# A change to a kernel

A Trainium2 kernel in Tile for eight cores. Each change is traced through the code before it is run; then its result is given, and at the end why.

## The inputs

From the reference program:

~~~python
kernel_name = 'mk_recurrent_d1_jaxref_r8_0b3c7f'
~~~

The reference program's inputs, by name, type and shape, before any split over the cores:

~~~text
L0_attn_hidden_states: bfloat16 [2, 1024, 512]
L0_attn_Wq: bfloat16 [4096, 512]
L0_attn_Wk: bfloat16 [1024, 512]
L0_attn_Wv: bfloat16 [1024, 512]
L0_attn_Wo: bfloat16 [512, 4096]
L0_attn_Wg: bfloat16 [4096, 512]
L0_attn_Win: bfloat16 [32, 512]
L0_attn_dt_bias: bfloat16 [32]
L0_attn_A_log_bias: bfloat16 [32]
L0_attn_gnorm_w: bfloat16 [128]
L0_ffn_gate: bfloat16 [8, 16]
L0_ffn_kernel: bfloat16 [512, 512]
L0_ffn_bias: bfloat16 [512]
L0_ffn_lora_A: bfloat16 [16, 32, 512]
L0_ffn_lora_B: bfloat16 [16, 512, 32]
L0_ffn_lora_A_shared: bfloat16 [32, 512]
L0_ffn_lora_B_shared: bfloat16 [512, 32]
~~~

## The kernel

This version passes the check below.

~~~python
import numpy as np
import ml_dtypes
from concourse import bass, mybir
BF = mybir.dt.bfloat16
F32 = mybir.dt.float32
F16 = mybir.dt.float16
ACT = mybir.ActivationFunctionType
ALU = mybir.AluOpType
ALL = ("core_a", "core_b", "hbm")
GROUPS = [list(range(8))]
def input_shard_spec():
    return {
        "L0_attn_Wq": (ALL, None),
        "L0_attn_Wk": (ALL, None),
        "L0_attn_Wv": (ALL, None),
        "L0_attn_Wg": (ALL, None),
        "L0_attn_Win": (ALL, None),
        "L0_attn_Wo": (None, ALL),
        "L0_attn_dt_bias": (ALL,),
        "L0_attn_A_log_bias": (ALL,),
        "L0_ffn_kernel": (None, ALL),
        "L0_ffn_bias": (ALL,),
        "L0_ffn_lora_B": (None, ALL, None),
        "L0_ffn_lora_B_shared": (ALL, None),
    }
def bf(a):
    return np.asarray(a, np.float32).astype(ml_dtypes.bfloat16)
def rope_tables():
    inv = 1.0 / 10000.0 ** (np.arange(0, 128, 2, dtype=np.float32) / 128)
    ang = np.arange(1024, dtype=np.float32)[:, None] * inv
    cos = np.concatenate([np.cos(ang)] * 2, -1).T
    sin = np.concatenate([-np.sin(ang), np.sin(ang)], -1).T
    return np.ascontiguousarray(cos), np.ascontiguousarray(sin)
def kernel(tc, ins, outs):
    from contextlib import ExitStack
    with ExitStack() as es:
        build(tc, {k: v for k, v in ins.items()}, outs[0], es)
PIECES = [(0, 4), (4, 4), (8, 4), (12, 2), (14, 1), (15, 1)]
def build(tc, ins, out, es):
    nc = tc.nc
    V, A, P, T, S = nc.vector, nc.scalar, nc.gpsimd, nc.tensor, nc.sync
    g = {k[3:]: v for k, v in ins.items()}
    x = g["attn_hidden_states"]
    pid = nc.sync.partition_id()
    ii = np.arange(128)
    cos_np, sin_np = rope_tables()
    c_id = nc.inline_tensor(bf(np.eye(128)), "c_id")
    c_tri = nc.inline_tensor((ii[:, None] <= ii[None, :]).astype(np.float32), "c_tri")
    c_trs = nc.inline_tensor((ii[:, None] > ii[None, :]).astype(np.float32), "c_trs")
    c_neg = nc.inline_tensor(bf(np.where(ii[:, None] > ii[None, :], -1e30, 0.0)), "c_neg")
    c_cos = nc.inline_tensor(cos_np, "c_cos")
    c_sin = nc.inline_tensor(sin_np, "c_sin")
    rr0 = np.zeros((128, 4, 128), np.float32)
    ll0 = np.zeros((128, 2, 128), np.float32)
    ll0[0:3] = 1.0
    for r in range(3, 23):
        rr0[r, (r - 3) % 4] = 1.0
    for r in range(1, 64):
        ll0[22 + r, 0, r] = 1.0
        ll0[22 + r, 1, 64 + r] = 1.0
        for half in range(2):
            rr0[22 + r, :, 64 * half : 64 * half + r] = -1e30
    ll0[86, 0, 64:] = 1.0
    rr0[86, :, 0:64] = -1e30
    c_rr = nc.inline_tensor(bf(rr0.reshape(128, 512)), "c_rr")
    c_ll = nc.inline_tensor(bf(ll0.reshape(128, 256)), "c_ll")
    sel = np.zeros((16, 4, 128), np.float32)
    for kt in range(4):
        for p in range(128):
            sel[4 * kt + p // 32, kt, p] = 1.0
    c_sel = nc.inline_tensor(bf(sel.reshape(16, 512)), "c_sel")
    dl = (ii[:, None] % 32 == np.arange(32)[None, :]).astype(np.float32)
    c_dl = nc.inline_tensor(bf(dl), "c_dl")
    const = es.enter_context(tc.tile_pool(name="const", bufs=1))
    work = es.enter_context(tc.tile_pool(name="work", bufs=2))
    ps = es.enter_context(tc.tile_pool(name="ps", bufs=1, space=bass.MemoryType.PSUM))
    dram = es.enter_context(tc.tile_pool(name="dram", bufs=1, space=bass.MemoryType.DRAM))
    def ct(shape, dt, name, tag=None, bufs=1):
        return const.tile(shape, dt, name=name, tag=tag or name, bufs=bufs)
    def wt(shape, dt, name, bufs=2):
        return work.tile(shape, dt, name=name, tag=name, bufs=bufs)
    def pt(tag, shape=(128, 512), dt=F32):
        if tag == "pa":
            rot[0] += 1
            tag = f"pa{rot[0] % 4}"
        return ps.tile(list(shape), dt, name=tag, tag=tag, bufs=1)
    rot = [0]
    early = ["pa", "pa", "psY", "pa", "pa"]
    turn = [0]
    def pe(shape=(128, 512), dt=F32):
        if not early:
            return pt("pa", shape, dt)
        turn[0] += 1
        return pt(early[turn[0] % len(early)], shape, dt)
    def load(eng, name, src, shape, dt=BF, tag=None, bufs=1):
        t = ct(shape, dt, name, tag, bufs)
        eng.dma_start(out=t[:], in_=src)
        return t
    ET = mybir.EngineType
    es.enter_context(tc.manual_schedule(engines={ET.PE, ET.Activation, ET.DVE, ET.Pool, ET.SP}))
    xt = ct([128, 2, 512], BF, "xt")
    for b in range(2):
        S.dma_start(out=xt[:, b, :], in_=x[b, bass.ds(pid * 128, 128), :])
    ident = load(A, "ident", c_id[:, :], [128, 128])
    win_n = load(A, "win_n", g["attn_Win"][:, :], [4, 512])
    al_b = load(A, "al_b", g["attn_A_log_bias"][None, :].broadcast_to((128, 4)), [128, 4])
    wk_n = load(A, "wk_n", g["attn_Wk"][:, :], [128, 512])
    dtb_b = load(A, "dtb_b", g["attn_dt_bias"][None, :].broadcast_to((128, 4)), [128, 4])
    wq_n = load(S, "wq_n", g["attn_Wq"].rearrange("(h p) k -> p h k", p=128), [128, 4, 512], tag="t4", bufs=4)
    cosT = ct([128, 1024], F32, "cosT")
    sinT = ct([128, 1024], F32, "sinT")
    S.dma_start(out=cosT[0:64, 0:512], in_=c_cos[0:64, 0:512])
    S.dma_start(out=sinT[0:64, 0:512], in_=c_sin[0:64, 0:512])
    wv_n = load(S, "wv_n", g["attn_Wv"][:, :], [128, 512])
    rrc = load(S, "rrc", c_rr[:, :].rearrange("r (h i) -> r h i", h=4), [128, 4, 128])
    llc = load(S, "llc", c_ll[:, :].rearrange("r (s j) -> r s j", s=2), [128, 2, 128])
    A.add_instruction(mybir.InstLoadActFuncSet(act_func_set_id=6, name=nc.get_next_instruction_name(), engine=ET.Activation))
    mhalf = ct([128, 4], F32, "mhalf")
    V.memset(mhalf[:], -0.5)
    ones_f = ct([128, 128], F32, "ones_f")
    V.memset(ones_f[:], 1.0)
    ones_b = ct([128, 1], BF, "ones_b")
    V.memset(ones_b[:], 1.0)
    LL = ct([128, 2, 16, 128], BF, "LL")
    RR = ct([128, 2, 4, 8, 128], BF, "RR")
    idh = ct([128, 128], F16, "idh")
    V.tensor_copy(out=idh[:], in_=ident[:])
    wqT = ct([128, 4, 512], BF, "wqT")
    wgT = ct([128, 4, 512], BF, "wgT")
    wkT = ct([128, 4, 128], BF, "wkT")
    wvT = ct([128, 4, 128], BF, "wvT")
    wiT = ct([128, 4, 4], BF, "wiT")
    woT = ct([128, 4, 512], BF, "woT")
    def tr_small(dst, src_w):
        tp = pt("pa", (128, 512), BF)
        for k in range(4):
            T.transpose(out=tp[:, k * 128 : (k + 1) * 128], in_=src_w[:, k * 128 : (k + 1) * 128], identity=ident[:])
        A.copy(out=dst[:].rearrange("p k d -> p (k d)"), in_=tp[:])
    def tr_big(dst, src_w, k, eng):
        tp = pe((128, 512), BF)
        for h in range(4):
            T.transpose(out=tp[:, h * 128 : (h + 1) * 128], in_=src_w[:, h, k * 128 : (k + 1) * 128], identity=ident[:])
        (A.copy if eng is A else V.tensor_copy)(out=dst[:, k, :], in_=tp[:])
    xna = [ct([128, 8, 4, 128], F16, f"xna{b}") for b in range(2)]
    mine = [ct([128, 4, 128], F16, f"mine{b}") for b in range(2)]
    st = ct([128, 2, 6], F32, "st")
    mv = ct([128, 2, 2], F32, "mv")
    rs = ct([128, 2], F32, "rs")
    xn = ct([128, 2, 512], F16, "xn")
    vr = ct([128, 2], F32, "vr")
    def var(b):
        V.bn_aggr(out=mv[:, b], in_=st[:, b])
        V.tensor_scalar(out=vr[:, b : b + 1], in0=mv[:, b, 1:2], scalar1=1e-5, scalar2=None, op0=ALU.add)
        P.tensor_tensor(out=rs[:, b : b + 1], in0=vr[:, b : b + 1], in1=mhalf[:, 0:1], op=ALU.pow)
    def norm(b):
        V.tensor_scalar(out=xn[:, b], in0=xt[:, b, :], scalar1=mv[:, b, 0:1], scalar2=rs[:, b : b + 1], op0=ALU.subtract, op1=ALU.mult)
        tp = pt("pa", (128, 512), F16)
        for k in range(4):
            T.transpose(out=tp[:, k * 128 : (k + 1) * 128], in_=xn[:, b, k * 128 : (k + 1) * 128], identity=idh[:])
        return tp
    def own(b, tp):
        V.tensor_copy(out=mine[b][:].rearrange("p k t -> p (k t)"), in_=tp[:])
    def spin(n):
        wp = pt("psY")
        for i in range(n):
            T.matmul(out=wp[:], lhsT=ident[:], rhs=wk_n[:], start=True, stop=True)
    with tc.collective(replica_groups=GROUPS, shared_outs=[t[:] for t in xna], sems=2) as cc:
        tp = pt("pa", (128, 4, 4), BF)
        for k in range(4):
            T.transpose(out=tp[:, k, :], in_=win_n[:, k * 128 : (k + 1) * 128], identity=ident[0:4, 0:4])
        A.copy(out=wiT[:], in_=tp[:])
        tr_small(wkT, wk_n)
        V.bn_stats(out=st[:, 0], in_=xt[:, 0, :])
        var(0)
        V.bn_stats(out=st[:, 1], in_=xt[:, 1, :])
        spin(4)
        tp0 = norm(0)
        var(1)
        own(0, tp0)
        expA = ct([128, 4], F32, "expA")
        A.activation(out=expA[:], in_=al_b[:], func=ACT.Exp)
        tr_big(wqT, wq_n, 0, A)
        own(1, norm(1))
        for b in range(2):
            inc = cc.remote_dma_broadcast_einops(xna[b][:], mine[b][:], remote_sem=cc.sems[b], repeat="R p k t -> S p R k t")
            cc.wait_inc(cc.sems[b], inc, acquire=[xna[b][:]])
    P.tensor_copy(out=cosT[64:128, 0:512], in_=cosT[0:64, 0:512])
    P.tensor_scalar(out=sinT[64:128, 0:512], in0=sinT[0:64, 0:512], scalar1=-1.0, scalar2=None, op0=ALU.mult)
    tri = ct([128, 128], F32, "tri")
    V.tensor_copy(out=tri[0:1, 0:1], in_=mine[1][0:1, 0, 0:1])
    S.dma_start(out=tri[:], in_=c_tri[:, :])
    trs = load(S, "trs", c_trs[:, :], [128, 128], F32)
    neg = load(S, "neg", c_neg[:, :], [128, 128])
    gate_t = load(S, "gate_t", g["ffn_gate"].rearrange("s n -> n s"), [16, 8])
    selc = load(S, "selc", c_sel[:, :], [16, 512])
    dlt = load(S, "dlt", c_dl[:, :], [128, 32])
    wg_n = load(S, "wg_n", g["attn_Wg"].rearrange("(h p) k -> p h k", p=128), [128, 4, 512], tag="t4", bufs=4)
    la = load(S, "la", g["ffn_lora_A"].rearrange("n r i -> (n r) i").rearrange("(t p) i -> p t i", p=128), [128, 4, 512], tag="t4", bufs=4)
    lb = load(S, "lb", g["ffn_lora_B"].rearrange("n o r -> o n r"), [64, 16, 32])
    gnw = load(S, "gnw", g["attn_gnorm_w"][:, None], [128, 1])
    wo_n = load(S, "wo_n", g["attn_Wo"].rearrange("(t p) k -> p t k", p=128), [128, 4, 512], tag="t4", bufs=4)
    las = load(S, "las", g["ffn_lora_A_shared"][:, :], [32, 512])
    lbs = load(S, "lbs", g["ffn_lora_B_shared"][:, :], [64, 32])
    kern = load(S, "kern", g["ffn_kernel"].rearrange("(t p) o -> p t o", p=128), [128, 4, 64])
    fb_b = load(S, "fb_b", g["ffn_bias"][None, :].broadcast_to((128, 64)), [128, 64])
    idf = ct([128, 128], F32, "idf")
    V.tensor_copy(out=idf[:], in_=ident[:])
    for k in range(1, 4):
        tr_big(wqT, wq_n, k, V if k == 2 else A)
    tr_small(wvT, wv_n)
    spin(5)
    A.copy(out=LL[:, 0], in_=llc[:, 0, :].unsqueeze(1).broadcast_to((128, 16, 128)))
    for b in range(2):
        V.tensor_copy(out=RR[:, b], in_=rrc[:].unsqueeze(2).broadcast_to((128, 4, 8, 128)))
    P.tensor_copy(out=LL[:, 1], in_=llc[:, 1, :].unsqueeze(1).broadcast_to((128, 16, 128)))
    kT = ct([128, 2, 1024], F16, "kT")
    ktm = ct([128, 2, 8, 128], BF, "ktm")
    vtm = ct([128, 2, 8, 128], BF, "vtm")
    fsl = ct([128, 2, 8, 64], F32, "fsl")
    qT, sg = {}, {}
    def proj(wT, n0, Q):
        b, q = divmod(Q, 2)
        pp = pe()
        for k in range(4):
            T.matmul(out=pp[:], lhsT=wT[:, k, n0 : n0 + 128], rhs=xna[b][:, 4 * q : 4 * q + 4, k, :], start=k == 0, stop=k == 3)
        return pp
    def rope(pp, cos, sin, dst):
        shape = list(pp.shape)
        held = {}
        def post():
            sw = wt([128, 512], F32, "sw", 3)
            flat = pp.rearrange("p n t -> p (n t)")
            A.copy(out=sw[0:64, :], in_=flat[64:128])
            A.copy(out=sw[64:128, :], in_=flat[0:64])
            m1 = wt([128, 512], F32, "m1", 3)
            swv = sw[:].rearrange("p (n t) -> p n t", n=shape[1])
            m1v = m1[:].rearrange("p (n t) -> p n t", n=shape[1])
            V.tensor_tensor(out=m1v, in0=pp, in1=cos.unsqueeze(1).broadcast_to(shape), op=ALU.mult)
            P.tensor_tensor(out=swv, in0=swv, in1=sin.unsqueeze(1).broadcast_to(shape), op=ALU.mult)
            held["x"] = (m1v, swv)
        def add(eng=V):
            m1v, swv = held["x"]
            eng.tensor_tensor(out=dst, in0=m1v, in1=swv, op=ALU.add)
        return post, add
    def do_v(Q):
        b, q = divmod(Q, 2)
        vp = pe((128, 4, 128))
        for j in range(4):
            for k in range(4):
                T.matmul(out=vp[:, j, :], lhsT=xna[b][:, 4 * q + j, k, :], rhs=wvT[:, k, :], start=k == 0, stop=k == 3)
        return (lambda: A.copy(out=vtm[:, b, 4 * q : 4 * q + 4, :], in_=vp[:])), None
    def do_k(Q):
        b, q = divmod(Q, 2)
        ts = slice(512 * q, 512 * q + 512)
        pp = proj(wkT, 0, Q)
        return rope(pp[:].unsqueeze(1), cosT[:, ts], sinT[:, ts], kT[:, b, ts].unsqueeze(1))
    def do_kt(Q):
        b, q = divmod(Q, 2)
        tp = pe((128, 512), F16)
        for j in range(4):
            c = 4 * q + j
            T.transpose(out=tp[:, j * 128 : (j + 1) * 128], in_=kT[:, b, c * 128 : (c + 1) * 128], identity=idh[:])
        return (lambda: A.copy(out=ktm[:, b, 4 * q : 4 * q + 4, :].rearrange("p c d -> p (c d)"), in_=tp[:])), None
    def proj_heads(wT, u):
        b, c = divmod(u, 8)
        pp = pe((128, 4, 128))
        for h in range(4):
            for k in range(4):
                T.matmul(out=pp[:, h, :], lhsT=wT[:, k, 128 * h : 128 * h + 128], rhs=xna[b][:, c, k, :], start=k == 0, stop=k == 3)
        return pp
    def do_q(u):
        c = u % 8
        qT[u] = ct([128, 4, 128], F16, f"qT{u}", tag="qT", bufs=4)
        ts = slice(128 * c, 128 * c + 128)
        return rope(proj_heads(wqT, u)[:], cosT[:, ts], sinT[:, ts], qT[u][:])
    def do_g(u):
        sg[u] = ct([128, 4, 128], BF, f"sg{u}", tag="sg", bufs=3)
        pp = proj_heads(wgT, u)
        def post():
            th = wt([128, 4, 128], BF, "th")
            A.activation(out=th[:], in_=pp[:], func=ACT.Tanh, scale=0.5)
            V.scalar_tensor_tensor(out=sg[u][:], in0=th[:], scalar=1.0, in1=pp[:], op0=ALU.add, op1=ALU.mult)
        return post, None
    def do_ffn(Q):
        b, q = divmod(Q, 2)
        fp = pt("pa", (128, 4, 64))
        for j in range(4):
            c = 4 * q + j
            for k in range(4):
                T.matmul(out=fp[:, j, :], lhsT=xna[b][:, c, k, :], rhs=weff[:, 4 * b + c // 2, k, :], start=k == 0, stop=k == 3)
        def post():
            fpre = wt([128, 4, 64], F32, "fpre", 1)
            V.tensor_tensor(out=fpre[:], in0=fp[:], in1=fb_b[:].unsqueeze(1).broadcast_to((128, 4, 64)), op=ALU.add)
            held["x"] = fpre
        def add():
            fpre = held["x"]
            fth = wt([128, 4, 64], F32, "fth", 1)
            A.activation(out=fth[:], in_=fpre[:], func=ACT.Tanh, scale=0.5)
            V.scalar_tensor_tensor(out=fsl[:, b, 4 * q : 4 * q + 4, :], in0=fth[:], scalar=1.0, in1=fpre[:], op0=ALU.add, op1=ALU.mult)
        held = {}
        return post, add
    state, Sm, qe, D, yps, ysqs, z1s, z2s, rstds, vws, parts, reds, fulls = ({} for _ in range(13))
    dt = ct([128, 2, 4, 8], F32, "dt")
    lnd = ct([128, 2, 4, 8], F32, "lnd")
    gg = ct([128, 2, 4, 8], F32, "gg")
    z = ct([128, 2, 4, 8], F32, "z")
    az = ct([128, 2, 4, 8], F32, "az")
    ggf = gg[:].rearrange("p b h c -> p (b h c)")
    rows = ct([64, 9, 128], BF, "rows")
    r1 = ct([64, 2, 128], F32, "r1")
    dr = dram.tile([9, 64, 128], BF, name="dr", tag="dr")
    egb = [ct([128, 4, 1024], BF, f"egb{b}") for b in range(2)]
    wj = ct([128, 2, 4, 8], F32, "wj")
    dec = ct([128, 2, 4, 8], F32, "dec")
    def do_dt(b):
        dtp = pt("psS", (128, 8, 4))
        for c in range(8):
            for k in range(4):
                T.matmul(out=dtp[:, c, :], lhsT=xna[b][:, c, k, :], rhs=wiT[:, k, :], start=k == 0, stop=k == 3)
        V.tensor_tensor(out=z[:, b], in0=dtp[:].rearrange("p c h -> p h c"), in1=dtb_b[:].unsqueeze(2).broadcast_to((128, 4, 8)), op=ALU.add)
    def chain0(b):
        V.scalar_tensor_tensor(out=az[:, b], in0=z[:, b], scalar=-1.0, in1=z[:, b], op0=ALU.mult, op1=ALU.max)
        A.activation(out=az[:, b], in_=az[:, b], func=ACT.Exp, scale=-1.0)
    def chain1(between):
        A.activation(out=az[:], in_=az[:], func=ACT.Ln, bias=1.0)
        V.scalar_tensor_tensor(out=dt[:], in0=z[:], scalar=0.0, in1=az[:], op0=ALU.max, op1=ALU.add)
        V.tensor_scalar(out=lnd[:], in0=dt[:], scalar1=1e-37, scalar2=None, op0=ALU.max)
        between()
        A.activation(out=lnd[:], in_=lnd[:], func=ACT.Ln)
        for b in range(2):
            V.scalar_tensor_tensor(out=gg[:, b], in0=dt[:, b], scalar=-1.0, in1=expA[:].unsqueeze(2).broadcast_to((128, 4, 8)), op0=ALU.mult, op1=ALU.mult)
    gps = []
    def chain2a():
        gp = pt("psS", (64, 2, 128))
        gps.append(gp)
        T.matmul(out=gp[:, 0, :], lhsT=ggf, rhs=tri[:], start=True, stop=True)
        T.matmul(out=gp[:, 1, :], lhsT=lnd[:].rearrange("p b h c -> p (b h c)"), rhs=idf[:], start=True, stop=True)
    def chain2b():
        gp = gps[0]
        V.tensor_copy(out=rows[:, 0, :], in_=gp[:, 0, :])
        V.tensor_tensor(out=r1[:, 0, :], in0=gp[:, 0, :], in1=rows[:, 0, :], op=ALU.subtract)
        V.tensor_copy(out=rows[:, 1, :], in_=r1[:, 0, :])
        V.tensor_tensor(out=rows[:, 2, :], in0=r1[:, 0, :], in1=rows[:, 1, :], op=ALU.subtract)
        V.tensor_copy(out=rows[:, 6, :], in_=gp[:, 1, :])
        V.tensor_tensor(out=rows[:, 7, :], in0=gp[:, 1, :], in1=rows[:, 6, :], op=ALU.subtract)
        V.tensor_scalar(out=rows[:, 3:6, :], in0=rows[:, 0:3, :], scalar1=-1.0, scalar2=None, op0=ALU.mult)
        S.dma_start(out=dr[0:8].rearrange("s r i -> r s i"), in_=rows[:, 0:8, :])
    def chain2c():
        A.activation(out=rows[:, 8, :], in_=gps[0][:, 0, :], func=ACT.Exp)
        S.dma_start(out=dr[8], in_=rows[:, 8, :])
        load_rows(0)
    def load_rows(b):
        rb = slice(32 * b, 32 * b + 32)
        S.dma_start(out=RR[0:3, b].rearrange("s h c i -> s (h c i)"), in_=dr[0:3, rb].rearrange("s r i -> s (r i)"))
        for half in range(2):
            S.dma_start(
                out=LL[3:23, half, 8 * b : 8 * b + 8].rearrange("r c i -> r (c i)"),
                in_=dr[3:8, rb].rearrange("s (h c) i -> s h (c i)", h=4),
            )
    def load_egb(Q):
        b, q = divmod(Q, 2)
        S.dma_start(
            out=egb[b][:, :, 512 * q : 512 * q + 512],
            in_=dr[8, 32 * b : 32 * b + 32].rearrange("(h c) i -> h (c i)", h=4)[:, 512 * q : 512 * q + 512].unsqueeze(0).broadcast_to((128, 4, 512)),
        )
    def chain3():
        sp = pt("pc", (128, 3, 64))
        T.matmul(out=sp[:, 0, :], lhsT=trs[:], rhs=ggf, start=True, stop=True)
        T.matmul(out=sp[:, 1, :], lhsT=ones_f[:], rhs=ggf, start=True, stop=True)
        T.matmul(out=sp[:, 2, :], lhsT=tri[:], rhs=ggf, start=True, stop=True)
        dp = pt("psD", (128, 4, 128))
        for h in range(4):
            T.matmul(out=dp[:, h, :], lhsT=gg[:, 0, h, 0:1].broadcast_to((128, 128)), rhs=tri[:], start=True, stop=False)
            T.matmul(out=dp[:, h, :], lhsT=ident[:], rhs=neg[:], start=False, stop=True)
        bias = ct([128, 4], F32, "bias")
        V.tensor_tensor(out=bias[:], in0=lnd[:, 0, :, 0], in1=sp[:, 2, 0:32:8], op=ALU.subtract)
        def post():
            D[0] = wt([128, 4, 128], BF, "D")
            for h in range(4):
                A.activation(out=D[0][:, h, :], in_=dp[:, h, :], func=ACT.Exp, bias=bias[:, h : h + 1])
            A.activation(out=wj[:].rearrange("p b h c -> p (b h c)"), in_=sp[:, 0, :], func=ACT.Exp)
            A.activation(out=dec[:].rearrange("p b h c -> p (b h c)"), in_=sp[:, 1, :], func=ACT.Exp)
        return post
    gnf = ct([128, 1], F32, "gnf")
    def do_woT(h):
        if h == 0:
            V.tensor_scalar(out=gnf[:], in0=gnw[:], scalar1=0.5, scalar2=None, op0=ALU.mult)
        tp = pt("pa", (128, 512), BF)
        for o in range(4):
            T.transpose(out=tp[:, o * 128 : (o + 1) * 128], in_=wo_n[:, o, h * 128 : (h + 1) * 128], identity=ident[:])
        if h % 2:
            V.tensor_scalar(out=woT[:, h, :], in0=tp[:], scalar1=gnf[:], scalar2=None, op0=ALU.mult)
        else:
            A.activation(out=woT[:, h, :], in_=tp[:], func=ACT.Copy, scale=gnf[:])
    gts = ct([128, 4, 8], BF, "gts")
    gm = ct([128, 4, 8, 32], BF, "gm")
    lbT = ct([128, 4, 64], BF, "lbT")
    lbsT = ct([32, 64], BF, "lbsT")
    ae = ct([128, 2, 512], BF, "ae")
    be = ct([128, 2, 64], BF, "be")
    base = ct([128, 4, 64], F32, "base")
    weff = ct([128, 8, 4, 64], BF, "weff")
    def ffn1():
        gtp = pt("pa", (128, 4, 8))
        for k in range(4):
            T.matmul(out=gtp[:, k, :], lhsT=selc[:, k * 128 : (k + 1) * 128], rhs=gate_t[:], start=True, stop=True)
        V.tensor_copy(out=gts[:], in_=gtp[:])
        for k in range(4):
            P.tensor_tensor(
                out=gm[:, k], in0=gts[:, k, :].unsqueeze(2).broadcast_to((128, 8, 32)),
                in1=dlt[:].unsqueeze(1).broadcast_to((128, 8, 32)), op=ALU.mult,
            )
    def ffn1b():
        tp = pt("pa", (128, 4, 64), BF)
        for k in range(4):
            T.transpose(out=tp[:, k, :], in_=lb[:].rearrange("o n r -> o (n r)")[:, k * 128 : (k + 1) * 128], identity=ident[0:64, 0:64])
        A.copy(out=lbT[:], in_=tp[:])
        tp = pt("pa", (32, 64), BF)
        T.transpose(out=tp[:], in_=lbs[:], identity=ident[0:64, 0:64])
        A.copy(out=lbsT[:], in_=tp[:])
    def ffn2(m):
        if m < 2:
            pp = pt("pa")
            for k in range(4):
                T.matmul(out=pp[:], lhsT=gm[:, k, 4 * m : 4 * m + 4, :].rearrange("p s r -> p (s r)"), rhs=la[:, k, :], start=k == 0, stop=k == 3)
            A.copy(out=ae[:, m, :], in_=pp[:])
            pp = pt("pa", (128, 64))
            for k in range(4):
                T.matmul(out=pp[:], lhsT=gm[:, k, 4 * m : 4 * m + 4, :].rearrange("p s r -> p (s r)"), rhs=lbT[:, k, :], start=k == 0, stop=k == 3)
            V.tensor_copy(out=be[:, m, :], in_=pp[:])
            return
        pp = pt("pa", (128, 4, 64))
        for k in range(4):
            T.matmul(out=pp[:, k, :], lhsT=las[:, k * 128 : (k + 1) * 128], rhs=lbsT[:], start=True, stop=True)
        V.tensor_tensor(out=base[:], in0=pp[:], in1=kern[:], op=ALU.add)
    def ffn3(s):
        pp = pt("pa", (128, 4, 64))
        r0 = 32 * (s % 4)
        for k in range(4):
            T.matmul(
                out=pp[:, k, :], lhsT=ae[r0 : r0 + 32, s // 4, k * 128 : (k + 1) * 128],
                rhs=be[r0 : r0 + 32, s // 4, :], start=True, stop=True, tile_position=(r0, 0),
            )
        V.tensor_tensor(out=weff[:, s], in0=pp[:], in1=base[:], op=ALU.add)
    def place(u):
        b, c = divmod(u, 8)
        Q, j = divmod(u, 4)
        return b, c, Q, slice(c * 128, (c + 1) * 128), slice(j * 128, (j + 1) * 128)
    def do_d(u):
        b, c, Q, cs, js = place(u)
        dp = pt("psD")
        for half in range(2):
            T.matmul(
                out=dp[:].rearrange("p (s h i) -> p s h i", s=2, h=4)[:, half], lhsT=LL[:, half, u, :],
                rhs=RR[:, b, :, c, 64 * half : 64 * half + 64], start=True, stop=True,
            )
        dps[u] = dp
    dps, sps = {}, {}
    def do_dexp(u):
        dp = dps[u]
        D[u] = wt([128, 4, 128], BF, "D")
        A.activation(
            out=D[u][:].rearrange("p h (s i) -> p s h i", s=2), in_=dp[:].rearrange("p (s h i) -> p s h i", s=2, h=4), func=ACT.Exp
        )
    def do_s(u):
        b, c, Q, cs, js = place(u)
        sp_ = pt("psS")
        T.matmul(out=sp_[:], lhsT=kT[:, b, cs], rhs=qT[u][:], start=True, stop=True)
        sps[u] = sp_
    def do_sm(u):
        sp_ = sps[u]
        Sm[u] = wt([128, 4, 128], BF, "Sm")
        V.tensor_tensor(out=Sm[u][:].rearrange("p h i -> p (h i)"), in0=sp_[:], in1=D[u][:].rearrange("p h i -> p (h i)"), op=ALU.mult)
    def do_qe(u):
        b, c, Q, cs, js = place(u)
        if c > 0:
            qe[u] = wt([128, 4, 128], BF, "qe")
            V.tensor_tensor(out=qe[u][:], in0=qT[u][:], in1=egb[b][:, :, cs], op=ALU.mult)
    def do_y(u):
        b, c, Q, cs, js = place(u)
        yp = yps[u] = pt("psY", (128, 4, 128))
        for h in range(4):
            T.matmul(out=yp[:, h, :], lhsT=vtm[:, b, c, :], rhs=Sm[u][:, h, :], start=True, stop=c == 0)
            if c > 0:
                T.matmul(out=yp[:, h, :], lhsT=state[b, c][:, h, :], rhs=qe[u][:, h, :], start=False, stop=True)
        ysqs[u] = wt([128, 4, 128], BF, "ysq")
        A.activation(out=ysqs[u][:], in_=yp[:], func=ACT.Square)
    def do_z1(u):
        b, c, Q, cs, js = place(u)
        yp = yps[u]
        z1s[u] = wt([128, 4, 128], BF, "z1")
        V.tensor_tensor(out=z1s[u][:], in0=yp[:], in1=sg[u][:], op=ALU.mult)
    def do_vw(u):
        b, c, Q, cs, js = place(u)
        if c < 7:
            vws[u] = wt([128, 4, 128], BF, "vw")
            if u == 0:
                P.tensor_tensor(
                    out=vws[u][:], in0=vtm[:, b, c, :].unsqueeze(1).broadcast_to((128, 4, 128)),
                    in1=wj[:, b, :, c].unsqueeze(2).broadcast_to((128, 4, 128)), op=ALU.mult,
                )
                return
            for h in range(4):
                A.activation(out=vws[u][:, h, :], in_=vtm[:, b, c, :], func=ACT.Copy, scale=wj[:, b, h, c : c + 1])
    sds = {}
    def do_sd(u):
        b, c, Q, cs, js = place(u)
        if 0 < c < 7:
            sds[u] = wt([128, 4, 128], F32, "sd", 2)
            P.tensor_tensor(out=sds[u][:], in0=state[b, c][:], in1=dec[:, b, :, c].unsqueeze(2).broadcast_to((128, 4, 128)), op=ALU.mult)
    cps = {}
    def do_cs(u):
        b, c, Q, cs, js = place(u)
        if c == 7:
            return
        cps[u] = pt("pc", (128, 4, 128))
        T.matmul(out=cps[u][:].rearrange("p h e -> p (h e)"), lhsT=ktm[:, b, c, :], rhs=vws[u][:].rearrange("p h e -> p (h e)"), start=True, stop=True)
    def do_state(u):
        b, c, Q, cs, js = place(u)
        if c == 7:
            return
        new = state[b, c + 1] = wt([128, 4, 128], BF, "state")
        if c == 0:
            A.copy(out=new[:], in_=cps[u][:])
        else:
            V.tensor_tensor(out=new[:], in0=cps[u][:], in1=sds[u][:], op=ALU.add)
    def do_ssq(u):
        ssp = pt("psS", (128, 4))
        for h in range(4):
            T.matmul(out=ssp[:, h : h + 1], lhsT=ysqs[u][:, h, :], rhs=ones_b[:], start=True, stop=True)
        ms = wt([128, 4], F32, "ms")
        V.tensor_scalar(out=ms[:], in0=ssp[:], scalar1=1.0 / 128, scalar2=1e-5, op0=ALU.mult, op1=ALU.add)
        rstds[u] = wt([128, 4], BF, "rstd")
        P.tensor_tensor(out=rstds[u][:], in0=ms[:], in1=mhalf[:], op=ALU.pow)
    def do_rb(u):
        rb = pt("pa", (128, 4, 128))
        for h in range(4):
            T.matmul(out=rb[:, h, :], lhsT=rstds[u][:, h : h + 1].broadcast_to((128, 128)), rhs=ident[:], start=True, stop=True)
        z2s[u] = wt([128, 4, 128], BF, "z2")
        V.tensor_tensor(out=z2s[u][:], in0=rb[:], in1=z1s[u][:], op=ALU.mult)
    def do_wo(u):
        op_ = pt("pa")
        for h in range(4):
            T.matmul(out=op_[:], lhsT=z2s[u][:, h, :], rhs=woT[:, h, :], start=h == 0, stop=h == 3)
        for i, (u0, n) in enumerate(PIECES):
            if u0 <= u < u0 + n:
                if u == u0:
                    parts[i] = ct([128, n, 512], BF, f"part{i}", tag="t4" if n == 4 else f"part{i}", bufs=4 if n == 4 else 1)
                A.copy(out=parts[i][:, u - u0, :], in_=op_[:])
    def open_cc(i, gathers):
        u0, n = PIECES[i]
        reds[i] = wt([128, n, 64], BF, "red", 3)
        for p in gathers:
            big = PIECES[p][1] == 4
            fulls[p] = ct([128, 8, PIECES[p][1], 64], BF, f"full{p}", tag="full" if big else f"full{p}", bufs=2 if big else 1)
        cm = tc.collective(
            replica_groups=GROUPS, shared_outs=[reds[i][:]] + [fulls[p][:] for p in gathers],
            shared_ins=[parts[i][:]], sems=1 + len(gathers),
        )
        cc = cm.__enter__()
        inc = cc.remote_dma_broadcast_einops(
            reds[i][:], parts[i][:], remote_sem=cc.sems[0], reduce="R p u (S f) -> S p u f", op=ALU.add,
        )
        cc.wait_inc(cc.sems[0], inc, acquire=[reds[i][:]], acquire_for_writing=[parts[i][:]])
        return cm, cc
    def do_fin(i):
        u0, n = PIECES[i]
        b, c = divmod(u0, 8)
        t1 = wt([128, n, 64], F32, "t1", 1)
        V.scalar_tensor_tensor(out=t1[:], in0=reds[i][:], scalar=0.5, in1=fsl[:, b, c : c + n, :], op0=ALU.mult, op1=ALU.mult)
        fins[i] = wt([128, n, 64], BF, "fin", 2)
        V.tensor_tensor(out=fins[i][:], in0=t1[:], in1=xres[b][:, c : c + n, :], op=ALU.add)
    def do_ag(cc, i, sem):
        do_fin(i)
        inc = cc.remote_dma_broadcast_einops(fulls[i][:], fins[i][:], remote_sem=cc.sems[sem], repeat="R p u f -> S p R u f")
        cc.wait_inc(cc.sems[sem], inc, acquire=[fulls[i][:]])
    def close_cc(cm):
        cm.__exit__(None, None, None)
    fins = {}
    def do_out(i):
        u0, n = PIECES[i]
        b, c = divmod(u0, 8)
        for u in range(n):
            S.dma_start(
                out=out[b, (c + u) * 128 : (c + u + 1) * 128, :].rearrange("p (r f) -> p r f", r=8),
                in_=fulls[i][:, :, u, :],
            )
    last = {u0 + n - 1: i for i, (u0, n) in enumerate(PIECES)}
    def nothing():
        pass
    def slot_a(u):
        return do_q(u + 2) if u + 2 < 16 else (nothing, None)
    def slot_b(u):
        return do_g(u + 1) if u + 1 < 16 else (nothing, None)
    def slot_c(u):
        Q, j = divmod(u, 4)
        if Q < 3 and j:
            return (do_k, do_v, do_kt)[j - 1](Q + 1)
        if u in (4, 8, 12):
            return do_ffn(Q - 1)
        if u == 13:
            return do_ffn(3)
        return nothing, None
    late = []
    do_dt(0)
    chain0(0)
    kpost, kadd = do_k(0)
    kpost()
    do_dt(1)
    chain0(1)
    q0post, q0add = do_q(0)
    vpost, _ = do_v(0)
    ffn1()
    chain1(vpost)
    kadd()
    q0post()
    chain2a()
    d0post = chain3()
    chain2b()
    q0add()
    ktpost, _ = do_kt(0)
    d0post()
    chain2c()
    for k in range(2):
        tr_big(wgT, wg_n, k, V)
    early.clear()
    do_s(0)
    q1post, q1add = do_q(1)
    do_sm(0)
    V.tensor_tensor(out=wj[:], in0=wj[:], in1=dt[:], op=ALU.mult)
    do_vw(0)
    ktpost()
    for k in range(2, 4):
        tr_big(wgT, wg_n, k, V)
    q1post()
    q1add(P)
    def rest():
        load_egb(0)
        load_rows(1)
        load_egb(1)
        S.dma_start(out=cosT[:, 512:1024], in_=c_cos[:, 512:1024])
        S.dma_start(out=sinT[:, 512:1024], in_=c_sin[:, 512:1024])
        for b in range(2):
            S.dma_start(out=xres[b][:], in_=x[b].rearrange("(c p) k -> p c k", p=128)[:, :, bass.ds(pid * 64, 64)])
        load_egb(2)
        load_egb(3)
    xres = [ct([128, 8, 64], BF, f"xres{b}") for b in range(2)]
    for u in range(16):
        Q, j = divmod(u, 4)
        more = u < 15
        do_y(u)
        do_cs(u)
        if u == 0:
            rest()
            do_g(0)[0]()
        if u < 13:
            post_a, add_a = slot_a(u)
            do_state(u)
            do_z1(u)
            do_ssq(u)
        else:
            post_a, add_a = slot_a(u)
            do_ssq(u)
            do_z1(u)
            do_state(u)
        for add in late:
            add()
        late = []
        if more:
            do_d(u + 1)
        post_a()
        if more:
            do_sd(u + 1)
            do_dexp(u + 1)
            do_vw(u + 1)
            do_qe(u + 1)
        post_b, add_b = slot_c(u)
        if more:
            do_s(u + 1)
        if more:
            do_sm(u + 1)
        post_b()
        if add_a:
            add_a(P)
        if u > 0:
            do_wo(u - 1)
        post_c, add_c = slot_b(u)
        do_rb(u)
        post_c()
        late = [a for a in (add_b, add_c) if a]
        if u == 0:
            do_woT(0)
            do_woT(1)
            ffn1b()
            ffn2(0)
            do_woT(2)
            do_woT(3)
        if u == 1:
            ffn2(1)
            ffn2(2)
        if u in (2, 3, 5, 6, 9, 10):
            ffn3({2: 0, 3: 1, 5: 2, 6: 3, 9: 4, 10: 5}[u])
        if u == 11:
            ffn3(6)
            ffn3(7)
        if u - 1 in last and last[u - 1] < 3:
            cm, cc = open_cc(last[u - 1], [last[u - 1]])
        if u - 2 in last and last[u - 2] < 3:
            i = last[u - 2]
            do_ag(cc, i, 1)
            close_cc(cm)
            do_out(i)
        if u == 14:
            cm, cc = open_cc(3, [])
            close_cc(cm)
    cm, cc = open_cc(4, [3])
    do_wo(15)
    do_ag(cc, 3, 1)
    close_cc(cm)
    do_out(3)
    cm, cc = open_cc(5, [4, 5])
    do_ag(cc, 4, 1)
    do_out(4)
    do_ag(cc, 5, 2)
    close_cc(cm)
    do_out(5)
~~~

## The check

Each version is built for the chip and then run in the instruction-level simulator with its race detector on. The run must end, and the outputs must be finite and agree with the reference within bounds. A version can fail by a data race, a semaphore race, a deadlock, NaN or inf, wrong values, a read of memory that it has not written, or a refusal by the build. The simulator fills memory that was never written with NaN and refuses most reads of bytes that still belong to an earlier tile. Tile gives a tile its slot at its first write; tiles of one tag take their slots in the order in which the code first writes them, while other ready work may be reordered; a deadlock over slots is found when the kernel is built.

## Change 1, to the kernel above

~~~diff
--- before.py
+++ after.py
@@ -85,13 +85,6 @@
             tag = f"pa{rot[0] % 4}"
         return ps.tile(list(shape), dt, name=tag, tag=tag, bufs=1)
     rot = [0]
-    early = ["pa", "pa", "psY", "pa", "pa"]
-    turn = [0]
-    def pe(shape=(128, 512), dt=F32):
-        if not early:
-            return pt("pa", shape, dt)
-        turn[0] += 1
-        return pt(early[turn[0] % len(early)], shape, dt)
     def load(eng, name, src, shape, dt=BF, tag=None, bufs=1):
         t = ct(shape, dt, name, tag, bufs)
         eng.dma_start(out=t[:], in_=src)
@@ -112,6 +105,9 @@
     S.dma_start(out=cosT[0:64, 0:512], in_=c_cos[0:64, 0:512])
     S.dma_start(out=sinT[0:64, 0:512], in_=c_sin[0:64, 0:512])
     wv_n = load(S, "wv_n", g["attn_Wv"][:, :], [128, 512])
+    tri = load(S, "tri", c_tri[:, :], [128, 128], F32)
+    trs = load(S, "trs", c_trs[:, :], [128, 128], F32)
+    neg = load(S, "neg", c_neg[:, :], [128, 128])
     rrc = load(S, "rrc", c_rr[:, :].rearrange("r (h i) -> r h i", h=4), [128, 4, 128])
     llc = load(S, "llc", c_ll[:, :].rearrange("r (s j) -> r s j", s=2), [128, 2, 128])
     A.add_instruction(mybir.InstLoadActFuncSet(act_func_set_id=6, name=nc.get_next_instruction_name(), engine=ET.Activation))
@@ -137,7 +133,7 @@
             T.transpose(out=tp[:, k * 128 : (k + 1) * 128], in_=src_w[:, k * 128 : (k + 1) * 128], identity=ident[:])
         A.copy(out=dst[:].rearrange("p k d -> p (k d)"), in_=tp[:])
     def tr_big(dst, src_w, k, eng):
-        tp = pe((128, 512), BF)
+        tp = pt("pa", (128, 512), BF)
         for h in range(4):
             T.transpose(out=tp[:, h * 128 : (h + 1) * 128], in_=src_w[:, h, k * 128 : (k + 1) * 128], identity=ident[:])
         (A.copy if eng is A else V.tensor_copy)(out=dst[:, k, :], in_=tp[:])
@@ -186,23 +182,9 @@
             cc.wait_inc(cc.sems[b], inc, acquire=[xna[b][:]])
     P.tensor_copy(out=cosT[64:128, 0:512], in_=cosT[0:64, 0:512])
     P.tensor_scalar(out=sinT[64:128, 0:512], in0=sinT[0:64, 0:512], scalar1=-1.0, scalar2=None, op0=ALU.mult)
-    tri = ct([128, 128], F32, "tri")
-    V.tensor_copy(out=tri[0:1, 0:1], in_=mine[1][0:1, 0, 0:1])
-    S.dma_start(out=tri[:], in_=c_tri[:, :])
-    trs = load(S, "trs", c_trs[:, :], [128, 128], F32)
-    neg = load(S, "neg", c_neg[:, :], [128, 128])
-    gate_t = load(S, "gate_t", g["ffn_gate"].rearrange("s n -> n s"), [16, 8])
-    selc = load(S, "selc", c_sel[:, :], [16, 512])
-    dlt = load(S, "dlt", c_dl[:, :], [128, 32])
-    wg_n = load(S, "wg_n", g["attn_Wg"].rearrange("(h p) k -> p h k", p=128), [128, 4, 512], tag="t4", bufs=4)
-    la = load(S, "la", g["ffn_lora_A"].rearrange("n r i -> (n r) i").rearrange("(t p) i -> p t i", p=128), [128, 4, 512], tag="t4", bufs=4)
-    lb = load(S, "lb", g["ffn_lora_B"].rearrange("n o r -> o n r"), [64, 16, 32])
-    gnw = load(S, "gnw", g["attn_gnorm_w"][:, None], [128, 1])
-    wo_n = load(S, "wo_n", g["attn_Wo"].rearrange("(t p) k -> p t k", p=128), [128, 4, 512], tag="t4", bufs=4)
-    las = load(S, "las", g["ffn_lora_A_shared"][:, :], [32, 512])
-    lbs = load(S, "lbs", g["ffn_lora_B_shared"][:, :], [64, 32])
-    kern = load(S, "kern", g["ffn_kernel"].rearrange("(t p) o -> p t o", p=128), [128, 4, 64])
-    fb_b = load(S, "fb_b", g["ffn_bias"][None, :].broadcast_to((128, 64)), [128, 64])
+    wg_n = ct([128, 4, 512], BF, "wg_n", tag="t4", bufs=4)
+    V.tensor_copy(out=wg_n[0:1, 0, 0:1], in_=mine[1][0:1, 0, 0:1])
+    S.dma_start(out=wg_n[:], in_=g["attn_Wg"].rearrange("(h p) k -> p h k", p=128))
     idf = ct([128, 128], F32, "idf")
     V.tensor_copy(out=idf[:], in_=ident[:])
     for k in range(1, 4):
@@ -220,31 +202,32 @@
     qT, sg = {}, {}
     def proj(wT, n0, Q):
         b, q = divmod(Q, 2)
-        pp = pe()
+        pp = pt("pa")
         for k in range(4):
             T.matmul(out=pp[:], lhsT=wT[:, k, n0 : n0 + 128], rhs=xna[b][:, 4 * q : 4 * q + 4, k, :], start=k == 0, stop=k == 3)
         return pp
     def rope(pp, cos, sin, dst):
         shape = list(pp.shape)
         held = {}
-        def post():
+        def post(between=lambda: None, eng=P):
             sw = wt([128, 512], F32, "sw", 3)
             flat = pp.rearrange("p n t -> p (n t)")
             A.copy(out=sw[0:64, :], in_=flat[64:128])
+            between()
             A.copy(out=sw[64:128, :], in_=flat[0:64])
             m1 = wt([128, 512], F32, "m1", 3)
             swv = sw[:].rearrange("p (n t) -> p n t", n=shape[1])
             m1v = m1[:].rearrange("p (n t) -> p n t", n=shape[1])
             V.tensor_tensor(out=m1v, in0=pp, in1=cos.unsqueeze(1).broadcast_to(shape), op=ALU.mult)
-            P.tensor_tensor(out=swv, in0=swv, in1=sin.unsqueeze(1).broadcast_to(shape), op=ALU.mult)
+            eng.tensor_tensor(out=swv, in0=swv, in1=sin.unsqueeze(1).broadcast_to(shape), op=ALU.mult)
             held["x"] = (m1v, swv)
-        def add(eng=V):
+        def add(eng=V, t0=0, t1=shape[2]):
             m1v, swv = held["x"]
-            eng.tensor_tensor(out=dst, in0=m1v, in1=swv, op=ALU.add)
+            eng.tensor_tensor(out=dst[:, :, t0:t1], in0=m1v[:, :, t0:t1], in1=swv[:, :, t0:t1], op=ALU.add)
         return post, add
     def do_v(Q):
         b, q = divmod(Q, 2)
-        vp = pe((128, 4, 128))
+        vp = pt("pa", (128, 4, 128))
         for j in range(4):
             for k in range(4):
                 T.matmul(out=vp[:, j, :], lhsT=xna[b][:, 4 * q + j, k, :], rhs=wvT[:, k, :], start=k == 0, stop=k == 3)
@@ -256,14 +239,14 @@
         return rope(pp[:].unsqueeze(1), cosT[:, ts], sinT[:, ts], kT[:, b, ts].unsqueeze(1))
     def do_kt(Q):
         b, q = divmod(Q, 2)
-        tp = pe((128, 512), F16)
+        tp = pt("pa", (128, 512), F16)
         for j in range(4):
             c = 4 * q + j
             T.transpose(out=tp[:, j * 128 : (j + 1) * 128], in_=kT[:, b, c * 128 : (c + 1) * 128], identity=idh[:])
         return (lambda: A.copy(out=ktm[:, b, 4 * q : 4 * q + 4, :].rearrange("p c d -> p (c d)"), in_=tp[:])), None
     def proj_heads(wT, u):
         b, c = divmod(u, 8)
-        pp = pe((128, 4, 128))
+        pp = pt("pa", (128, 4, 128))
         for h in range(4):
             for k in range(4):
                 T.matmul(out=pp[:, h, :], lhsT=wT[:, k, 128 * h : 128 * h + 128], rhs=xna[b][:, c, k, :], start=k == 0, stop=k == 3)
@@ -305,9 +288,8 @@
     gg = ct([128, 2, 4, 8], F32, "gg")
     z = ct([128, 2, 4, 8], F32, "z")
     az = ct([128, 2, 4, 8], F32, "az")
-    ggf = gg[:].rearrange("p b h c -> p (b h c)")
-    rows = ct([64, 9, 128], BF, "rows")
-    r1 = ct([64, 2, 128], F32, "r1")
+    ggf = gg[:].rearrange("p b h c -> p b (h c)")
+    rows = [ct([32, 9, 128], BF, f"rows{b}", tag="rows") for b in range(2)]
     dr = dram.tile([9, 64, 128], BF, name="dr", tag="dr")
     egb = [ct([128, 4, 1024], BF, f"egb{b}") for b in range(2)]
     wj = ct([128, 2, 4, 8], F32, "wj")
@@ -321,34 +303,32 @@
     def chain0(b):
         V.scalar_tensor_tensor(out=az[:, b], in0=z[:, b], scalar=-1.0, in1=z[:, b], op0=ALU.mult, op1=ALU.max)
         A.activation(out=az[:, b], in_=az[:, b], func=ACT.Exp, scale=-1.0)
-    def chain1(between):
-        A.activation(out=az[:], in_=az[:], func=ACT.Ln, bias=1.0)
-        V.scalar_tensor_tensor(out=dt[:], in0=z[:], scalar=0.0, in1=az[:], op0=ALU.max, op1=ALU.add)
-        V.tensor_scalar(out=lnd[:], in0=dt[:], scalar1=1e-37, scalar2=None, op0=ALU.max)
-        between()
-        A.activation(out=lnd[:], in_=lnd[:], func=ACT.Ln)
-        for b in range(2):
-            V.scalar_tensor_tensor(out=gg[:, b], in0=dt[:, b], scalar=-1.0, in1=expA[:].unsqueeze(2).broadcast_to((128, 4, 8)), op0=ALU.mult, op1=ALU.mult)
-    gps = []
-    def chain2a():
-        gp = pt("psS", (64, 2, 128))
-        gps.append(gp)
-        T.matmul(out=gp[:, 0, :], lhsT=ggf, rhs=tri[:], start=True, stop=True)
-        T.matmul(out=gp[:, 1, :], lhsT=lnd[:].rearrange("p b h c -> p (b h c)"), rhs=idf[:], start=True, stop=True)
-    def chain2b():
-        gp = gps[0]
-        V.tensor_copy(out=rows[:, 0, :], in_=gp[:, 0, :])
-        V.tensor_tensor(out=r1[:, 0, :], in0=gp[:, 0, :], in1=rows[:, 0, :], op=ALU.subtract)
-        V.tensor_copy(out=rows[:, 1, :], in_=r1[:, 0, :])
-        V.tensor_tensor(out=rows[:, 2, :], in0=r1[:, 0, :], in1=rows[:, 1, :], op=ALU.subtract)
-        V.tensor_copy(out=rows[:, 6, :], in_=gp[:, 1, :])
-        V.tensor_tensor(out=rows[:, 7, :], in0=gp[:, 1, :], in1=rows[:, 6, :], op=ALU.subtract)
-        V.tensor_scalar(out=rows[:, 3:6, :], in0=rows[:, 0:3, :], scalar1=-1.0, scalar2=None, op0=ALU.mult)
-        S.dma_start(out=dr[0:8].rearrange("s r i -> r s i"), in_=rows[:, 0:8, :])
-    def chain2c():
-        A.activation(out=rows[:, 8, :], in_=gps[0][:, 0, :], func=ACT.Exp)
-        S.dma_start(out=dr[8], in_=rows[:, 8, :])
-        load_rows(0)
+    def chain1a(b):
+        A.activation(out=az[:, b], in_=az[:, b], func=ACT.Ln, bias=1.0)
+        V.scalar_tensor_tensor(out=dt[:, b], in0=z[:, b], scalar=0.0, in1=az[:, b], op0=ALU.max, op1=ALU.add)
+        V.tensor_scalar(out=lnd[:, b], in0=dt[:, b], scalar1=1e-37, scalar2=None, op0=ALU.max)
+        V.scalar_tensor_tensor(out=gg[:, b], in0=dt[:, b], scalar=-1.0, in1=expA[:].unsqueeze(2).broadcast_to((128, 4, 8)), op0=ALU.mult, op1=ALU.mult)
+    def chain1b(b):
+        A.activation(out=lnd[:, b], in_=lnd[:, b], func=ACT.Ln)
+    gps, sdp = {}, {}
+    def chain2a(b, tag):
+        gp = gps[b] = pt(tag, (32, 2, 128))
+        T.matmul(out=gp[:, 0, :], lhsT=ggf[:, b], rhs=tri[:], start=True, stop=True)
+        T.matmul(out=gp[:, 1, :], lhsT=lnd[:, b].rearrange("p h c -> p (h c)"), rhs=idf[:], start=True, stop=True)
+    def chain2b(b):
+        gp, rw = gps[b], rows[b]
+        r1 = wt([32, 128], F32, "r1", 1)
+        V.tensor_copy(out=rw[:, 0, :], in_=gp[:, 0, :])
+        V.tensor_tensor(out=r1[:], in0=gp[:, 0, :], in1=rw[:, 0, :], op=ALU.subtract)
+        V.tensor_copy(out=rw[:, 1, :], in_=r1[:])
+        V.tensor_tensor(out=rw[:, 2, :], in0=r1[:], in1=rw[:, 1, :], op=ALU.subtract)
+        V.tensor_copy(out=rw[:, 6, :], in_=gp[:, 1, :])
+        V.tensor_tensor(out=rw[:, 7, :], in0=gp[:, 1, :], in1=rw[:, 6, :], op=ALU.subtract)
+        V.tensor_scalar(out=rw[:, 3:6, :], in0=rw[:, 0:3, :], scalar1=-1.0, scalar2=None, op0=ALU.mult)
+        S.dma_start(out=dr[0:8, 32 * b : 32 * b + 32].rearrange("s r i -> r s i"), in_=rw[:, 0:8, :])
+    def chain2c(b):
+        A.activation(out=rows[b][:, 8, :], in_=gps[b][:, 0, :], func=ACT.Exp)
+        S.dma_start(out=dr[8, 32 * b : 32 * b + 32], in_=rows[b][:, 8, :])
     def load_rows(b):
         rb = slice(32 * b, 32 * b + 32)
         S.dma_start(out=RR[0:3, b].rearrange("s h c i -> s (h c i)"), in_=dr[0:3, rb].rearrange("s r i -> s (r i)"))
@@ -363,11 +343,18 @@
             out=egb[b][:, :, 512 * q : 512 * q + 512],
             in_=dr[8, 32 * b : 32 * b + 32].rearrange("(h c) i -> h (c i)", h=4)[:, 512 * q : 512 * q + 512].unsqueeze(0).broadcast_to((128, 4, 512)),
         )
-    def chain3():
-        sp = pt("pc", (128, 3, 64))
-        T.matmul(out=sp[:, 0, :], lhsT=trs[:], rhs=ggf, start=True, stop=True)
-        T.matmul(out=sp[:, 1, :], lhsT=ones_f[:], rhs=ggf, start=True, stop=True)
-        T.matmul(out=sp[:, 2, :], lhsT=tri[:], rhs=ggf, start=True, stop=True)
+    def chain3a(b, tag):
+        sp = sdp[b] = pt(tag, (128, 3, 32))
+        T.matmul(out=sp[:, 0, :], lhsT=trs[:], rhs=ggf[:, b], start=True, stop=True)
+        T.matmul(out=sp[:, 1, :], lhsT=ones_f[:], rhs=ggf[:, b], start=True, stop=True)
+    def chain3b(b):
+        sp = sdp[b]
+        A.activation(out=wj[:, b].rearrange("p h c -> p (h c)"), in_=sp[:, 0, :], func=ACT.Exp)
+        A.activation(out=dec[:, b].rearrange("p h c -> p (h c)"), in_=sp[:, 1, :], func=ACT.Exp)
+        V.tensor_tensor(out=wj[:, b], in0=wj[:, b], in1=dt[:, b], op=ALU.mult)
+    def first_d():
+        sp = sdp[0]
+        T.matmul(out=sp[:, 2, :], lhsT=tri[:], rhs=ggf[:, 0], start=True, stop=True)
         dp = pt("psD", (128, 4, 128))
         for h in range(4):
             T.matmul(out=dp[:, h, :], lhsT=gg[:, 0, h, 0:1].broadcast_to((128, 128)), rhs=tri[:], start=True, stop=False)
@@ -378,8 +365,6 @@
             D[0] = wt([128, 4, 128], BF, "D")
             for h in range(4):
                 A.activation(out=D[0][:, h, :], in_=dp[:, h, :], func=ACT.Exp, bias=bias[:, h : h + 1])
-            A.activation(out=wj[:].rearrange("p b h c -> p (b h c)"), in_=sp[:, 0, :], func=ACT.Exp)
-            A.activation(out=dec[:].rearrange("p b h c -> p (b h c)"), in_=sp[:, 1, :], func=ACT.Exp)
         return post
     gnf = ct([128, 1], F32, "gnf")
     def do_woT(h):
@@ -605,45 +590,51 @@
     do_dt(0)
     chain0(0)
     kpost, kadd = do_k(0)
-    kpost()
+    chain1a(0)
+    kpost(lambda: chain1b(0))
+    q0post, q0add = do_q(0)
+    chain2a(0, "psY")
+    chain3a(0, "pc")
+    d0post = first_d()
+    q0post(eng=V)
+    kadd(V, 0, 128)
+    kadd(P, 128, 512)
+    q0add()
+    d0post()
+    vpost, _ = do_v(0)
+    chain2b(0)
+    do_s(0)
+    ktpost, _ = do_kt(0)
+    chain3b(0)
+    chain2c(0)
+    vpost()
+    do_vw(0)
     do_dt(1)
     chain0(1)
-    q0post, q0add = do_q(0)
-    vpost, _ = do_v(0)
-    ffn1()
-    chain1(vpost)
-    kadd()
-    q0post()
-    chain2a()
-    d0post = chain3()
-    chain2b()
-    q0add()
-    ktpost, _ = do_kt(0)
-    d0post()
-    chain2c()
-    for k in range(2):
-        tr_big(wgT, wg_n, k, V)
-    early.clear()
-    do_s(0)
+    do_sm(0)
+    chain1a(1)
+    chain1b(1)
+    ktpost()
     q1post, q1add = do_q(1)
-    do_sm(0)
-    V.tensor_tensor(out=wj[:], in0=wj[:], in1=dt[:], op=ALU.mult)
-    do_vw(0)
-    ktpost()
-    for k in range(2, 4):
-        tr_big(wgT, wg_n, k, V)
-    q1post()
-    q1add(P)
+    gate_t = load(S, "gate_t", g["ffn_gate"].rearrange("s n -> n s"), [16, 8])
+    selc = load(S, "selc", c_sel[:, :], [16, 512])
+    dlt = load(S, "dlt", c_dl[:, :], [128, 32])
+    la = load(S, "la", g["ffn_lora_A"].rearrange("n r i -> (n r) i").rearrange("(t p) i -> p t i", p=128), [128, 4, 512], tag="t4", bufs=4)
+    load_rows(0)
+    gnw = load(S, "gnw", g["attn_gnorm_w"][:, None], [128, 1])
+    wo_n = load(S, "wo_n", g["attn_Wo"].rearrange("(t p) k -> p t k", p=128), [128, 4, 512], tag="t4", bufs=4)
+    lb = load(S, "lb", g["ffn_lora_B"].rearrange("n o r -> o n r"), [64, 16, 32])
+    las = load(S, "las", g["ffn_lora_A_shared"][:, :], [32, 512])
+    lbs = load(S, "lbs", g["ffn_lora_B_shared"][:, :], [64, 32])
+    kern = load(S, "kern", g["ffn_kernel"].rearrange("(t p) o -> p t o", p=128), [128, 4, 64])
+    fb_b = load(S, "fb_b", g["ffn_bias"][None, :].broadcast_to((128, 64)), [128, 64])
     def rest():
         load_egb(0)
-        load_rows(1)
         load_egb(1)
         S.dma_start(out=cosT[:, 512:1024], in_=c_cos[:, 512:1024])
         S.dma_start(out=sinT[:, 512:1024], in_=c_sin[:, 512:1024])
         for b in range(2):
             S.dma_start(out=xres[b][:], in_=x[b].rearrange("(c p) k -> p c k", p=128)[:, :, bass.ds(pid * 64, 64)])
-        load_egb(2)
-        load_egb(3)
     xres = [ct([128, 8, 64], BF, f"xres{b}") for b in range(2)]
     for u in range(16):
         Q, j = divmod(u, 4)
@@ -652,6 +643,10 @@
         do_cs(u)
         if u == 0:
             rest()
+            for k in range(4):
+                tr_big(wgT, wg_n, k, V if k % 2 else A)
+            q1post()
+            q1add(P)
             do_g(0)[0]()
         if u < 13:
             post_a, add_a = slot_a(u)
@@ -689,15 +684,27 @@
         post_c()
         late = [a for a in (add_b, add_c) if a]
         if u == 0:
+            ffn1()
             do_woT(0)
             do_woT(1)
-            ffn1b()
-            ffn2(0)
             do_woT(2)
             do_woT(3)
         if u == 1:
+            ffn1b()
+            ffn2(0)
+        if u == 2:
+            ffn2(2)
+            chain2a(1, "pa")
+            chain2b(1)
+            chain2c(1)
+            load_rows(1)
+            load_egb(2)
+            load_egb(3)
+        if u == 3:
+            chain3a(1, "pa")
+            chain3b(1)
+        if u == 5:
             ffn2(1)
-            ffn2(2)
         if u in (2, 3, 5, 6, 9, 10):
             ffn3({2: 0, 3: 1, 5: 2, 6: 3, 9: 4, 10: 5}[u])
         if u == 11:
~~~

### Trace

1. Hunks in order.
 - `early`, `turn` and `pe()` go; their users take `pt("pa")`.
 - `tri`, `trs` and `neg` load on S ahead of `rrc`.
 - After the collective, the other loads leave and `wg_n` (tag `t4`) alone remains, with a V touch reading `mine[1]`.
 - `rope`'s `post` gains `between` and `eng`; `add` gains a column range.
 - `ggf` is viewed per batch. `rows` becomes two [32, 9, 128] tiles of tag `rows`, bufs 1. `r1` becomes a work tile.
 - `chain1` to `chain3` are split per batch, with PSUM tags passed in.
 - The prologue is reordered: `do_s(0)` now comes before `do_dt(1)`, and `do_sm(0)` after it. Late loads follow `do_q(1)`.
 - At u = 0 the four `tr_big(wgT, ...)` stand before `q1post()`; `ffn1` follows at the tail. The remaining FFN and batch-1 chain work moves to u = 1, 2, 3 and 5.

2. PSUM layout. `pt` gives bufs=1 to each tag: `pa0` to `pa3`, `psY`, `psS`, `psD`, `pc`. That is eight tags of one bank each, and the Trainium skill's PSUM page gives eight 2 KiB banks. A second tile of a tag can start only after the first tile's last access.

3. `manual_schedule` names PE, Activation, DVE, Pool and SP, so each of these engines issues in the written order. Slot waits must therefore be satisfiable by instructions that stand earlier in each queue, not by later ones moved up.

4. Tag `psY` in the prologue: `spin(4)`, `spin(5)`, then `chain2a(0, "psY")`. The readers of `gps[0]` are `chain2b(0)` on V and `chain2c(0)` on A, both written before `do_y(0)`, the next `psY` tile. Those waits point backwards.

5. Tag `pc`: `chain3a(0, "pc")` and `first_d` write `sp`. It is read by the `bias` subtraction and by `chain3b(0)`, all before `do_cs(0)`. Index 2 of `sp` has 32 columns, and `0:32:8` picks c = 0 for each head. Closed.

6. Tag `psS`, in order. `do_dt(0)` writes `dtp`, and V reads it in the same function. Next is `do_s(0)`: `sp_ = pt("psS")`, written by a matmul; its only reader is `do_sm(0)`, `V.tensor_tensor(out=Sm[u]..., in0=sp_[:], ...)`. Between them stands `do_dt(1)`, whose `dtp = pt("psS", (128, 8, 4))` is the third tile of the tag.

7. Does `do_sm(0)` come before `do_dt(1)` in the V queue? The prologue reads `do_s(0)`, `do_kt(0)`, `chain3b(0)`, `chain2c(0)`, `vpost()`, `do_vw(0)`, `do_dt(1)`, `chain0(1)`, `do_sm(0)`. It does not. The V queue holds `V.tensor_tensor(out=z[:, 1], in0=dtp...)`, then the `az` operation of `chain0(1)`, then the `Sm[0]` multiply.

8. Following the waits: the first matmul of `do_dt(1)` on PE needs the one `psS` slot, held by `sp_` until the `Sm[0]` multiply has read it. That multiply stands behind the `z[:, 1]` add on V. The add needs the 32 matmuls of `do_dt(1)`. PE waits on V and V waits on PE, a closed cycle independent of timing. In the earlier order both `do_dt` calls preceded `do_s(0)`, so no cycle stood there.

9. Tag family `pa`: the removed `early` list changes the rotation. Let `do_q(1)` take `pa` number n (mod 4). Until `q1post()`, the following `pt` calls are `do_y(0)` (`psY`), `do_cs(0)` (`pc`), and four `tr_big` calls taking n+1, n+2, n+3 and n+4. The last is the slot of q1's `pp` again.

10. Is that `pp` read before `tr_big` k = 3? `q1post()` follows the loop. Its V read is the `m1v` multiply, queued behind V's copy for k = 3. That copy waits for the k = 3 transposes, which wait for the slot of `pp`, which waits for `m1v`. The PE and V queues form a second cycle, met later than that of step 8.

11. Tag `t4`, four slots: `wq_n`, `wg_n`, `la`, `wo_n`, then `part0` at u = 1, `part1` at u = 5 and `part2` at u = 9. `wq_n` is last read by the k = 3 transposes of `wqT`, `wg_n` at u = 0, and `la` by `ffn2(1)` at u = 5. Each release precedes the next claim.

12. Tag `rows`: `rows[0]` is last read by the `dr[8, 0:32]` DMA, and `rows[1]` is first written by `chain2b(1)` at u = 2. That wait is backwards too.

13. FFN order: `ffn1` at the tail of u = 0 supplies `gm`; `ffn1b` and `ffn2(0)` run at u = 1, and `ffn2(2)` writes `base` before `ffn3(0)` at u = 2. `ffn2(1)` at u = 5 precedes `ffn3(4)` at u = 9. `do_ffn(0)` at u = 4 reads `weff` 0 and 1, written at u = 2 and 3. No unwritten read.

14. Batch 1 statistics: `load_rows(1)` and `load_egb(2)`, `load_egb(3)` are at u = 2 and `chain3b(1)` is at u = 3. The first batch-1 use of `LL` and `RR` is `do_d(8)` at u = 7, and of `wj` is `do_vw(8)`. For batch 0, `load_rows(0)` precedes `do_d(1)`, and its `dr` rows were stored by `chain2b(0)`.

15. Operand legality: the moved sine multiply on V reads SBUF `sw` and `sin`, while Pool's share of `kadd` touches only SBUF `m1`, `sw` and `kT`. No GpSimd operand is in PSUM, in line with the Trainium skill's PSUM page. The 32-row `rows` operations start at partition 0.

16. Ranking: the `psS` cycle of step 8 holds on every schedule that keeps the listed queues in order, and it comes first. The `pa` cycle of step 10 stands behind it. Data order elsewhere closes. The expected failure is a slot deadlock reported when the kernel is built, between `do_dt(1)` and `do_sm(0)`.

Verdict before the run: it deadlocks (chance of passing: 3 in 100).

### Result

The version deadlocked.

~~~text
concourse.bass_interp.DeadlockException: Deadlock detected!
Tile psS_429 (needed by I-430, InstMatmult from kernel.py::301) is waiting for a slot of tag 'psS' (without tag= or offset=, a tile's tag is its name) of pool 'ps' (bufs=1); all of that tag's slots are held by psS_414.
If the tiles on a line above must be live at the same time, raise bufs= for their tag or give some of them another tag.
Core 0, ins I-431, InstMatmult from kernel.py::301 deadlocked waiting for instruction I-430, InstMatmult from kernel.py::301 to start in instruction I-431
Core 0, ins I-432, InstMatmult from kernel.py::301 deadlocked waiting for instruction I-431, InstMatmult from kernel.py::301 to start in instruction I-432
Core 0, ins I-437, InstMatmult from kernel.py::301 deadlocked waiting for instruction I-433, InstMatmult from kernels/tile_own_a
~~~

## Trying a fix

Step 8 found it: I-430 is the first matmul of `do_dt(1)`, psS_429 its `dtp`, and psS_414 the `sp_` of `do_s(0)`. `do_sm(0)` must therefore precede `do_dt(1)`. Step 10's `pa` cycle needs `q1post()` before the fourth `tr_big`; both orders are mended.

~~~diff
--- before.py
+++ after.py
@@ -610,7 +610,7 @@
     vpost()
     do_vw(0)
+    do_sm(0)
     do_dt(1)
     chain0(1)
-    do_sm(0)
     chain1a(1)
     chain1b(1)
@@ -644,8 +644,8 @@
         if u == 0:
             rest()
+            q1post()
+            q1add(P)
             for k in range(4):
                 tr_big(wgT, wg_n, k, V if k % 2 else A)
-            q1post()
-            q1add(P)
             do_g(0)[0]()
         if u < 13:
~~~

`Sm[0]` needs only `D[0]` and `sp_`, both issued earlier, so the `psS` wait points backwards. The `pp` of `do_q(1)` is now read before `tr_big` claims its slot four `pa` tiles later. No tile is added, and `sw` and `m1` keep three slots, enough for k, q0 and q1. The recounted `pc`, `psY`, `t4` and `rows` waits also close. A race or wrong value hidden by the failed build is the remaining risk, and a modest one. Chance of passing: 88 in 100.

The patched version passed the check.

The pass confirms that the patched order builds and agrees with the reference; it was not run on a chip. It cures the fault. The try's "must therefore precede" is too strong: a `pa` tag for the `dtp` of `do_dt(1)` would also part the two. Given up are batch 1's `z` work ahead of `Sm[0]` and the `wgT` copies ahead of `q1post()`. The second hunk was not tested alone, so its need rests on the count.

## Why change 1 failed

The rule is that a tag with one slot admits its next tile only after the last use of the present one, and that use may neither be queued behind nor wait for work that needs the next tile. The message gives the slot and its holder; the code's `manual_schedule` gives the queue order. Before the change, both `do_dt` calls, each with its `z` add, preceded `do_s(0)`. The same rule governs `pa`, where `q1post()` came before any fourth later tile of the rotation.

On a chip. The build stops while the instructions are being ordered, so no program exists and nothing reaches a chip.

The trace in hindsight. The verdict was right. Steps 6 to 8 decided it, and the message confirms the tag, its bufs=1 and the waiting matmul.

The second cycle of steps 9 and 10 was never shown by a run of its own. The count holds, and the patched version, which moves `q1post()` ahead of the four `tr_big` calls, does not have it.

The failing build stopped before it could fully test steps 4, 5 and 11 to 14. The patched version leaves what they describe in place and passes, which agrees with their closures.

To carry over. When a prologue is reordered under a manual schedule with one-slot PSUM tags, list each tag's tiles in written order and check that the last use of each neither stands, on its own queue, behind anything that needs the next tile of that tag, directly or through another queue, nor itself waits for such work.
